# A change to a kernel

A Trainium2 kernel in raw Bass for eight cores. Each change is traced through the code before it is run; then its result is given, and at the end why.

## The inputs

From the reference program:

~~~python
kernel_name = 'mk_vit_tower_d4_tok_img256_r4_0267ca'
~~~

The reference program's inputs, by name, type and shape, before any split over the cores:

~~~text
x: float32 [2, 64, 128, 64]
L0_tok_W: float32 [64, 1152]
L0_attn_W: float32 [64, 64]
L0_ffn_gate_w: float32 [64, 16]
L0_ffn_gate_b: float32 [16]
L0_ffn_w1: float32 [16, 64, 128]
L0_ffn_w2: float32 [16, 64, 128]
L0_ffn_w3: float32 [16, 128, 64]
L1_attn_ln1_g: float32 [64]
L1_attn_ln1_b: float32 [64]
L1_attn_qkv_w: float32 [64, 192]
L1_attn_qkv_b: float32 [192]
L1_attn_bias_table: float32 [1023]
L1_attn_scale: float32 []
L1_attn_proj_w: float32 [64, 64]
L1_attn_proj_b: float32 [64]
L1_attn_ln2_g: float32 [64]
L1_attn_ln2_b: float32 [64]
L1_ffn_router_w: float32 [8, 64]
L1_ffn_w1: float32 [8, 64, 64]
L1_ffn_b1: float32 [8, 64]
L1_ffn_w2: float32 [8, 64, 64]
L1_ffn_b2: float32 [8, 64]
L2_attn_Wq: float32 [4, 64, 64]
L2_attn_Wk: float32 [4, 64, 64]
L2_attn_Wv: float32 [4, 64, 64]
L2_attn_Wo: float32 [4, 64, 64]
L2_attn_bo: float32 [4, 64]
L2_attn_ln1_g: float32 [4, 64]
L2_attn_ln1_b: float32 [4, 64]
L2_attn_W1: float32 [4, 64, 256]
L2_attn_b1: float32 [4, 256]
L2_attn_W2: float32 [4, 256, 64]
L2_attn_b2: float32 [4, 64]
L2_attn_ln2_g: float32 [4, 64]
L2_attn_ln2_b: float32 [4, 64]
L2_ffn_router_w1: float32 [64, 32]
L2_ffn_router_b1: float32 [32]
L2_ffn_router_w2: float32 [32, 6]
L2_ffn_router_b2: float32 [6]
L2_ffn_expert_w1: float32 [6, 64, 64]
L2_ffn_expert_b1: float32 [6, 64]
L2_ffn_expert_w2: float32 [6, 64, 64]
L2_ffn_expert_b2: float32 [6, 64]
L2_ffn_expert_w3: float32 [6, 64, 64]
L2_ffn_expert_b3: float32 [6, 64]
L3_attn_WQ: float32 [64, 512]
L3_attn_WK: float32 [64, 512]
L3_attn_WV: float32 [64, 512]
L3_attn_Wout: float32 [512, 64]
L3_attn_bout: float32 [64]
L3_ffn_sW1: float32 [64, 64]
L3_ffn_sb1: float32 [64]
L3_ffn_sW2: float32 [64, 128]
L3_ffn_sb2: float32 [128]
L3_ffn_sW3: float32 [128, 64]
L3_ffn_sb3: float32 [64]
L3_ffn_eW1: float32 [4, 64, 128]
L3_ffn_eb1: float32 [4, 128]
L3_ffn_eW2: float32 [4, 128, 64]
L3_ffn_eb2: float32 [4, 64]
L3_ffn_eW3: float32 [4, 64, 64]
L3_ffn_eb3: float32 [4, 64]
L3_ffn_gW: float32 [64, 4]
L3_ffn_gb: float32 [4]
~~~

## The kernel

This version passes the check below. Parts that the changes do not touch are left out, as marked.

~~~python
from contextlib import ExitStack
import numpy as np
import concourse.bass as bass
from concourse import mybir
F32 = mybir.dt.float32
F32R = mybir.dt.float32r
U32 = mybir.dt.uint32
ACT = mybir.ActivationFunctionType
ALU = mybir.AluOpType
AX = mybir.AxisListType
P = 128
CORES, BATCHES = 8, 2
SHARES = CORES // BATCHES
C, TIME, V = 64, 128, 64
D = 64
# ... lines 16 to 19 left out
BANK = 512
G = N // BANK
# ... lines 22 to 24 left out
FREQ = 2 * (PATCH // 2 + 1)
TAP_FEATURES = P // FREQ
# ... lines 27 to 29 left out
E0, H0 = 16, 128
# ... lines 31 to 35 left out
QT = TPG // 2
AHEAD = 2
# ... lines 38 to 127 left out
        self.sem, self.base = nc.alloc_semaphore(name), 0
# ... lines 129 to 138 left out
        self.nc, self.ctx, self.counters, self.named = nc, ctx, {}, {}
        self.full, self.row = full_layout(), row_layout()
        self.early, self.mid, self.late = split_layout_early(), split_layout_mid(), split_layout_late()
    def sb(self, name, shape, dt=F32, ctx=None):
        self.named[name] = self.named.get(name, 0) + 1
        if self.named[name] > 1:
            name = f"{name}_{self.named[name]}"
        return (ctx or self.ctx).enter_context(self.nc.sbuf_tensor(name, shape, dt))
# ... lines 147 to 150 left out
    def w(self, name):
        return self.w_full[:, self.full[name]]
# ... lines 153 to 157 left out
def embed_stage(tw, x, wk, early, full, row):
    nc, h, ps = tw.nc, tw.h, tw.ps
    NB = NPATCH + 1
    PARTS = 2
    NI = NPATCH // 2 // PARTS
# ... lines 163 to 169 left out
    with ExitStack() as ctx:
# ... lines 171 to 179 left out
        def _(sp):
            sp.dma_start(wks[:, :], wk).then_inc(wk_landed, 16)
            blocks = x[0].rearrange("c (m u s) v -> u c m (s v)", u=2, s=4)
            first = 2 * NI + 1
# ... lines 184 to 209 left out
        def _(pe):
# ... lines 211 to 223 left out
            for b in range(PARTS):
                pe.wait_ge(x_landed[b], 16 * 2 * (b + 1))
                for k in range(8):
                    hh, s = k // 4, k % 4
                    for par in range(2):
                        first = 2 * NI * b + hh + par
# ... lines 230 to 256 left out
def split_early(tw, pool):
    rest = slice(tw.early["l0_attn"].stop, tw.early.n)
    pool.wait_ge(tw.early_landed, 32)
    pool.tensor_scalar(tw.early_hi[:, rest], tw.early_raw[:, rest], 1.0, 1.0, ALU.mult, ALU.mult).then_inc(tw.early_hi_made, 1)
# ... lines 261 to 264 left out
class Norm:
    def __init__(self, tw, ctx, tpg, twice=False, kind="ln_"):
        self.tw, self.tpg, self.twice, self.begun = tw, tpg, twice, 0
        nt = G * tpg
        self.parts_of, self.xc = tw.sb("ln_parts_of", [P, nt, 6], ctx=ctx), tw.sb("ln_xc", [P, nt, D], ctx=ctx)
        self.spread, self.rstd = tw.sb("ln_spread", [P, nt, 2], ctx=ctx), tw.sb("ln_rstd", [P, nt], ctx=ctx)
# ... lines 271 to 332 left out
    def keep_warm(self, pe, bank, first, products, early=False):
        self.tw.keep_warm(bank, products)
        for s, n in ((self.taken, 1), (self.taken, G), (self.normed, 1))[:2 if early else 3]:
            pe.wait_ge(s.sem, s(first + n))
# ... lines 337 to 351 left out
def norm_stage(tw, src, gamma=None, beta=None, keep=None, turn=True, router=None, load=None, tpg=TPG, norm=None, warm=3):
# ... lines 353 to 357 left out
    W = tpg * P
    IDLE, IDLE_LATE = 1, 5
    with ExitStack() as ctx:
# ... lines 361 to 365 left out
        if load:
            @block.sync
            def _(sp):
                tile, source, landed = load
                sp.dma_start(tile, source).then_inc(landed, 16)
        @block.vector
        def _(dve):
# ... lines 373 to 377 left out
            if turn:
# ... lines 379 to 384 left out
                nc.vector.tensor_copy(tw.xt[:, W * (G - 1):W * G], tw.ps[:, G - 1, 0:W]).then_inc(xt_last.sem, 1)
# ... lines 386 to 388 left out
        def _(act):
            if turn:
# ... lines 391 to 394 left out
                for g in range(G - 1):
                    act.wait_ge(turned.sem, turned(g + 1))
                    nc.scalar.copy(tw.xt[:, W * g:W * (g + 1)], tw.ps[:, g, 0:W]).then_inc(xt_copied.sem, 1)
# ... lines 398 to 404 left out
        if turn:
            @block.tensor
            def _(pe):
# ... lines 408 to 414 left out
                if router:
# ... lines 416 to 421 left out
                    for i in range(AHEAD):
                        router.ups.products(pe, i)
# ... lines 424 to 434 left out
def attention_stage(tw, name, groups, QT, scale, q_hi, q_lo, keys, value, post, bias_strips, finish, out, beside=None,
                    behind=None, following=None, warm=0):
    nc, ps = tw.nc, tw.ps
    UG = 2 * QT
    NG = len(groups)
    U = UG * NG
# ... lines 441 to 444 left out
    o_ready, o_copied, y_ready, y_scaled, inv_ready, y_added = (
        tw.counter(x) for x in ("o_ready", "o_copied", "y_ready", "y_scaled", "inv_ready", "y_added"))
    unscaled = tw.counter("s_unscaled")
    S_BANK, T_BANK, O_BANK = 0, 4, 6
    n_add = 2 if finish != "store" else 0
    with ExitStack() as ctx:
        prob = tw.sb(name + "_prob", [P, 2, N], ctx=ctx)
        prob_t = tw.sb(name + "_prob_t", [P, 2, 2, NT, Q], ctx=ctx)
        nmax = tw.sb(name + "_nmax", [P, U], ctx=ctx)
        raw_max = tw.sb(name + "_raw_max", [P, U], ctx=ctx)
# ... lines 455 to 464 left out
        def _(pe):
            for i in range(U + 2 * UG + 5):
                if i < U:
                    g, j, nt = parts(i)
                    _, q0, k0, _ = groups[g]
# ... lines 470 to 474 left out
                    for mh in range(2):
                        for k, q in enumerate((q_hi, q_lo)):
                            mm = nc.tensor.matmul(ps[:, S_BANK + 2 * (i % 2) + mh, :],
                                                  q(g, j)[:, q0[j] + nt * P:q0[j] + nt * P + P],
                                                  keys[:, k0[j] + mh * BANK:k0[j] + mh * BANK + BANK],
                                                  start=(k == 0), stop=(k == 1))
                    mm.then_inc(s_ready.sem, 1)
                if 2 <= i < U + 2:
# ... lines 483 to 494 left out
                if 0 <= g < NG:
                    members = groups[g][0]
# ... lines 497 to 516 left out
        def _(act):
            for i in range(U + 2 * UG + 5):
                if 2 <= i < U + 2:
# ... lines 520 to 529 left out
                if i < U:
# ... lines 531 to 534 left out
                    source = ps[:, S_BANK + 2 * (i % 2):S_BANK + 2 * (i % 2) + 2, :].rearrange("p a b -> p (a b)")
                    if bias_strips is not None:
                        source = logits[:, i % 2, :]
                    nc.scalar.activation(prob[:, i % 2, :], source, ACT.Exp, bias=nmax[:, i:i + 1], scale=scale,
# ... lines 539 to 546 left out
        def _(dve):
            for i in range(U + 2 * UG + 5):
                if i < U:
                    g, j, nt = parts(i)
                    dve.wait_ge(s_ready.sem, s_ready(i + 1))
                    source = ps[:, S_BANK + 2 * (i % 2):S_BANK + 2 * (i % 2) + 2, :].rearrange("p a b -> p (a b)")
                    if bias_strips is not None:
                        qt = groups[g][3] + QT * j + nt
# ... lines 555 to 558 left out
                        nc.vector.tensor_tensor_reduce(
                            logits[:, i % 2, :], source, bias_strips[:, qt, :], 1.0, -3.0e38,
                            ALU.add, ALU.max, raw_max[:, i:i + 1]).then_inc(biased.sem, 1)
                        dve.wait_ge(biased.sem, biased(i + 1))
                        nc.vector.tensor_scalar(nmax[:, i:i + 1], raw_max[:, i:i + 1], -1.0, None, ALU.mult)\
                            .then_inc(maxed.sem, 1)
                    elif scale == 1.0:
                        nc.vector.tensor_reduce(nmax[:, i:i + 1], source, AX.X, ALU.max, negate=True)\
                            .then_inc(maxed.sem, 1)
                    else:
                        nc.vector.tensor_reduce(raw_max[:, i:i + 1], source, AX.X, ALU.max, negate=True)\
                            .then_inc(unscaled.sem, 1)
                        dve.wait_ge(unscaled.sem, unscaled(i + 1))
                        nc.vector.tensor_scalar(nmax[:, i:i + 1], raw_max[:, i:i + 1], scale, None, ALU.mult)\
                            .then_inc(maxed.sem, 1)
                if bias_strips is None and 2 <= i < U + 2:
# ... lines 575 to 586 left out
                if s == 0 and g == NG - 1 and following:
                    if n_add:
                        dve.wait_ge(y_added.sem, y_added(n_add))
# ... lines 590 to 592 left out
                if s == 0 and 0 <= g < NG:
                    dve.wait_ge(y_ready.sem, y_ready(g + 1))
                    dve.wait_ge(inv_ready.sem, inv_ready(g + 1))
                    if g >= 2 and n_add:
                        dve.wait_ge(y_added.sem, y_added(n_add * (g - 1)))
                    rows = ps[:, O_BANK + g % 2, 0:Q].rearrange("p (n e) -> p n e", n=UG)
                    if finish == "store":
                        for j in range(2):
                            ins = nc.vector.tensor_tensor(
                                out(g, j), ps[:, O_BANK + g % 2, 0:Q].rearrange("p (n j e) -> p n j e", n=QT, j=2)[:, :, j],
                                wide(inv[:, g, :, j], D), ALU.mult)
                        ins.then_inc(y_scaled.sem, 1)
                        behind.finish(dve, g, y_scaled)
                    else:
                        nc.vector.tensor_tensor(y_sb[:, g % 2].rearrange("p n j e -> p (n j) e"), rows,
                                                wide(inv[:, g].rearrange("p n j -> p (n j)"), D), ALU.mult)\
                            .then_inc(y_scaled.sem, 1)
        @block.gpsimd
        def _(pool):
# ... lines 612 to 615 left out
            for g in range(NG if n_add else 0):
                pool.wait_ge(y_scaled.sem, y_scaled(g + 1))
                for j in range(2):
                    if g or j:
                        pool.wait_ge(y_added.sem, y_added(2 * g + j))
                    pool.tensor_tensor(out(g, j), out(g, j), y_sb[:, g % 2, :, j, :], ALU.add)\
                        .then_inc(y_added.sem, 1)
                if following and g == 0:
                    following.begin_root(pool)
    for s in (s_ready, maxed, p_ready, pt_first, pt_second):
        s.passed(U)
    if scale != 1.0:
        unscaled.passed(U)
    if bias_strips is not None:
        biased.passed(U)
    p_turned.passed(2 * U)
    for s in (o_ready, o_copied, y_ready, y_scaled, inv_ready):
        s.passed(NG)
    y_added.passed(n_add * NG)
def project_stage(tw, jobs, values=None):
    nc, ps = tw.nc, tw.ps
    made, hi_made, lo_made = (tw.counter(x) for x in ("pj_made", "pj_hi", "pj_lo"))
    values_made, copied_act, copied_dve = (tw.counter(x) for x in ("vl_made", "vl_act", "vl_dve"))
    if values:
        value_parts, cols, value_dst, value_bias = values
        PER_BANK = BANK // cols
# ... lines 642 to 644 left out
    assert NV <= 8 and sum(job[3] == "keys" for job in jobs) <= 2
    act_values = [v for v in range(NV) if value_bias is None and (v % 2 == 0 or v == NV - 1)]
    dve_values = [v for v in range(NV) if v not in act_values]
    with ExitStack() as ctx:
        high = tw.sb("key_high", [P, 2, BANK], ctx=ctx)
# ... lines 650 to 654 left out
        def _(pe):
            for n, (weights, col, bias, kind, dst) in enumerate(jobs):
                wait_bank_free(pe, n)
                width = BANK // len(weights)
# ... lines 659 to 719 left out
class Router:
    def __init__(self, tw, experts, gate, bias, second_softmax, selectors, ups, next_func=None, hidden=None, tpg=TPG):
        self.tw, self.E, self.gate, self.bias, self.second = tw, experts, gate, bias, second_softmax
        self.selectors, self.ups, self.next_func, self.hidden = selectors, ups, next_func, hidden
# ... lines 724 to 735 left out
        tw, E, nt = self.tw, self.E, self.nt
# ... lines 737 to 750 left out
        self.both = tw.sb("rt_both", [P, nt, E], ctx=ctx)
# ... lines 752 to 756 left out
    def score(self, pe, g):
        nc, tw = self.tw.nc, self.tw
        if self.hidden:
# ... lines 760 to 765 left out
            groups = [g - 1] * (g > 0) + [g] * (g == G - 1)
        else:
            groups = [g]
        for q in groups:
            if self.hidden:
                pe.wait_ge(self.hidden_kept.sem, self.hidden_kept(q + 1))
            source = self.rh if self.hidden else tw.xt
            gates = self.gate if self.split else (self.gate,)
            for t in range(self.tpg * q, self.tpg * q + self.tpg):
                for k, gate in enumerate(gates):
                    mm = nc.tensor.matmul(self.logits[q][:, t % self.tpg, :], source[:, t * P:(t + 1) * P], gate,
                                          start=(k == 0), stop=(k == len(gates) - 1))
            mm.then_inc(self.made.sem, 1)
    def keep_warm(self, pe, bank, products):
        self.tw.keep_warm(bank, products)
        for step in range(2, self.LAST - 1, 2):
            pe.wait_ge(self.step.sem, self.after(step, G - 1))
            self.tw.keep_warm(bank, products)
    def turn(self, pe):
        nc, tw = self.tw.nc, self.tw
# ... lines 786 to 791 left out
    def exponentials(self, act):
        nc, tw = self.tw.nc, self.tw
# ... lines 794 to 800 left out
        for b in range(G):
            act.wait_ge(self.step.sem, self.after(self.GAP, b))
            out, source = (self.ebelow, self.below) if self.second else (self.e2, self.gap)
            nc.scalar.activation(out[:, half(b)], source[:, half(b)], ACT.Exp).then_inc(self.ex.sem, 1)
# ... lines 805 to 810 left out
        for i in range(AHEAD):
            self.ups.activate(act, i)
        for g in range(1, G, 2):
            act.wait_ge(self.turned.sem, self.turned(g + 1))
            nc.scalar.copy(tw.ct[:, self.w * g:self.w * g + self.w], tw.ps[:, self.TURN + g, 0:self.w])
    def clear(self, pool):
        pool.memset(self.lg[:, :, :], -3.0e38).then_inc(self.cleared.sem, 1)
        pool.memset(self.cp[:, :, :, :], 0.0).then_inc(self.cleared.sem, 1)
        pool.tensor_scalar(self.selectors[:, :, :], wide(self.tw.w("expert_rows")[:, 0:self.E], self.selectors.shape[2]),
                           1.0, 1.0, ALU.mult, ALU.mult)
    def choose(self, dve):
        nc, tw, E = self.tw.nc, self.tw, self.E
# ... lines 823 to 826 left out
        lg, top, idx, idf, wt, hit, c2, both, cp = (self.lg, self.top, self.idx, self.idf, self.wt, self.hit, self.c2,
                                                    self.both, self.cp)
# ... lines 829 to 857 left out
        assert taken[0] == self.GAP
# ... lines 859 to 865 left out
        if self.second:
# ... lines 867 to 872 left out
            for b in range(G):
                wait_step(b, 7)
                done(b, nc.vector.scalar_tensor_tensor(out=self.share[:, half(b)], in0=self.ebelow[:, half(b), E],
                                                       scalar=-1.0, in1=self.sm[:, half(b)], op0=ALU.add, op1=ALU.mult))
            assert taken[0] == self.SHARE
# ... lines 878 to 889 left out
        for b in range(G):
            wait_step(b, hits + 2)
            done(b, nc.vector.tensor_tensor(wt[:, half(b), 1], self.e2[:, half(b)], wt[:, half(b), 0], ALU.mult))
        for b in range(G):
            wait_step(b, hits + 3)
            for k in range(2):
                ins = nc.vector.tensor_tensor(c2[:, half(b), k], hit[:, half(b), k], wide(wt[:, half(b), k], E), ALU.mult)
# ... lines 897 to 906 left out
        assert taken[0] == taken[1] == self.LAST
        for g in range(0, G, 2):
            dve.wait_ge(self.turned.sem, self.turned(g + 1))
            nc.vector.tensor_copy(tw.ct[:, self.w * g:self.w * g + self.w], tw.ps[:, self.TURN + g, 0:self.w])
# ... lines 911 to 919 left out
class SwigluUps:
    def __init__(self, tw, ctx):
        self.tw = tw
        self.up, self.silu, self.up2, self.gated = (
            tw.counter(x) for x in ("x0_up", "x0_silu", "x0_up2", "x0_gated"))
        self.silus = tw.sb("x0_silus", [P, 2, BANK], ctx=ctx)
    def products(self, pe, i):
        nc, tw = self.tw.nc, self.tw
        t, e = i // E0, i % E0
        for k, name, read, made in ((0, "l0_w1", self.silu, self.up), (2, "l0_w2", self.gated, self.up2)):
            first = tw.early[name].start + e * H0
            if i >= 2:
                pe.wait_ge(read.sem, read(i - 1))
            for n, part in enumerate((tw.early_hi, tw.early_lo)):
                mm = nc.tensor.matmul(tw.ps[:, k + i % 2, :], part[:, first:first + H0],
                                      tw.xt[:, t * BANK:(t + 1) * BANK], start=(n == 0), stop=(n == 1))
            mm.then_inc(made.sem, 1)
# ... lines 937 to 941 left out
class PairUps:
    def __init__(self, tw, ctx, pairs, w1, b1, func, two_layers, shared=None, tpg=TPG):
        self.tw, self.pairs, self.w1, self.b1, self.func, self.shared = tw, pairs, w1, b1, func, shared
        self.units, self.width = pairs + (1 if shared else 0), tpg * P
        self.up, self.act1, self.mid_ready, self.hid_ready = (
            tw.counter(x) for x in ("xp_up", "xp_act1", "xp_mid", "xp_hidden"))
        self.read = self.mid_ready if two_layers else self.hid_ready
        self.hidden = tw.sb("xp_a1", [P, 2, 2, self.width], ctx=ctx)
    def is_shared(self, u):
        return u % self.units == self.pairs
    def products(self, pe, i):
        nc, tw, W = self.tw.nc, self.tw, self.width
        t = i // self.units
        if i >= 2:
            pe.wait_ge(self.act1.sem, self.act1(i - 1))
        weights = self.shared["w1"] if self.is_shared(i) else self.w1(i % self.units)
        for k, parts in enumerate(weights if isinstance(weights, list) else [weights]):
            for n, part in enumerate(parts):
                mm = nc.tensor.matmul(tw.ps[:, 2 * (i % 2) + k, 0:W], part, tw.xt[:, t * W:(t + 1) * W],
                                      start=(n == 0), stop=(n == 1))
        mm.then_inc(self.up.sem, 1)
    def activate(self, act, i):
        act.wait_ge(self.up.sem, self.up(i + 1))
        if i >= 2:
            act.wait_ge(self.read.sem, self.read(i - 1))
        for k, b in enumerate([self.shared["b1"]] if self.is_shared(i) else self.b1(i % self.units)):
            ins = self.tw.nc.scalar.activation(self.hidden[:, i % 2, k, :], self.tw.ps[:, 2 * (i % 2) + k, 0:self.width],
                                               self.func, bias=b)
        ins.then_inc(self.act1.sem, 1)
def swiglu_experts_stage(tw, h, ups, later, following):
    nc, ps = tw.nc, tw.ps
    U = G * E0
# ... lines 974 to 983 stand in the diff
        block = ctx.enter_context(nc.Block())
        @block.sync
        def _(sp):
            for raw, (src, _, _) in zip(raws, later):
                for half in range(2):
                    sp.dma_start(raw[64 * half:64 * half + 64, :], src).then_inc(tw.later_landed, 16)
        @block.gpsimd
        def _(pool):
            pool.wait_ge(tw.later_landed, 32 * len(later))
            for n, (raw, (_, hi, lo)) in enumerate(zip(raws, later)):
                pool.tensor_scalar(hi[:, :], raw[:, :], 1.0, 1.0, ALU.mult, ALU.mult).then_inc(tw.later_hi, 1)
# ... lines 995 to 997 left out
            for n in range(2 * LAYERS):
                first, last = ("l2_w1", "l2_w1") if n % 2 else ("l2_k", "l2_qv")
                cols = slice(tw.mid[f"{first}{n // 2}"].start, tw.mid[f"{last}{n // 2}"].stop)
                gamma = tw.w("l2_ln_g")[:, n:n + 1]
                if n:
                    pool.wait_ge(tw.gamma_lo, n)
                pool.tensor_scalar(gained[:, :], tw.mid_raw[:, cols], gamma, 1.0, ALU.mult, ALU.mult)\
                    .then_inc(tw.gamma_in, 1)
                pool.wait_ge(tw.gamma_in, n + 1)
                pool.tensor_scalar(tw.mid_hi[:, cols], gained[:, :], 1.0, 1.0, ALU.mult, ALU.mult).then_inc(tw.gamma_hi, 1)
                pool.wait_ge(tw.gamma_hi, n + 1)
                pool.tensor_tensor(tw.mid_lo[:, cols], gained[:, :], tw.mid_hi[:, cols].bitcast(F32), ALU.subtract)\
                    .then_inc(tw.gamma_lo, 1)
# ... lines 1011 to 1034 stand in the diff
                                              tw.w("fold"), start=True, stop=True)
                    mm.then_inc(y_ready.sem, 1)
        @block.scalar
        def _(act):
            for i in range(U + 4):
                if AHEAD <= i < U:
                    ups.activate(act, i)
                t = (i - 2) // E0 - 1
                if (i - 2) % E0 == 0 and 0 <= t < G:
                    act.wait_ge(down.sem, down(E0 * (t + 1)))
                    nc.scalar.copy(yt[:, t % 2, :], ps[:, Y + t % 2, :]).then_inc(y_copied.sem, 1)
        @block.vector
        def _(dve):
            for i in range(U + 4):
                if i < U:
                    dve.wait_ge(silu.sem, silu(i + 1))
                    dve.wait_ge(up2.sem, up2(i + 1))
                    nc.vector.tensor_tensor(gt[:, i % 2, :], silus[:, i % 2, :], ps[:, 2 + i % 2, :], ALU.mult)\
# ... lines 1053 to 1061 stand in the diff
                    if t == G - 1:
                        dve.wait_ge(y_added.sem, y_added(1))
                        following.begin(dve, h)
                    dve.wait_ge(y_ready.sem, y_ready(t + 1))
                    rows = h[:, TPG * t:TPG * t + TPG, :]
                    nc.vector.tensor_tensor(rows, rows, ps[:, Y + t % 2, 0:TPG * D].rearrange("p (k d) -> p k d", d=D),
                                            ALU.add).then_inc(y_added.sem, 1)
    for s in (up, up2, spread, silu, gated, hid_ready, down):
        s.passed(U)
    for s in (y_copied, y_ready, y_added):
        s.passed(G)
def pair_experts_stage(tw, h, ups, mid, w3, b3, extra, following=None, groups=G, tpg=TPG):
# ... lines 1074 to 1086 stand in the diff
        MID, LAG = 5, (1 if mid is not None else 0)
        def spread_bank(u):
            return 4 if mid is not None else 4 + u % 2
        @block.tensor
        def _(pe):
            for i in range(U + 4):
                if AHEAD <= i < U:
                    ups.products(pe, i)
                u = i - 1
                if mid is not None and 0 <= u < U:
                    pe.wait_ge(act1.sem, act1(u + 1))
                    if u >= 1:
                        if is_shared(u - 1):
                            pe.wait_ge(hid_ready.sem, hid_ready(u))
                        else:
                            pe.wait_ge(act2.sem, act2(routed_to[u - 1]))
                    if is_shared(u):
                        mm = nc.tensor.matmul(ps[:, MID, 0:W], shared["w2"], a1[:, u % 2, 0, :], start=True, stop=True)
                    else:
                        ms = mid[0](u % NS)
                        if isinstance(ms, list):
                            for k, m in enumerate(ms):
                                mm = nc.tensor.matmul(ps[64 * k:64 * k + 64, MID, 0:W], m, a1[:, u % 2, k, :],
                                                      start=True, stop=True)
# ... lines 1111 to 1126 stand in the diff
                    cols = slice(t * W, (t + 1) * W)
                    nc.tensor.matmul(ps[:, spread_bank(u), 0:W],
                                     tw.sel64[:, 2 * q:2 * q + 2, :].rearrange("p a b -> p (a b)"),
                                     tw.ct[:, cols], start=True, stop=True).then_inc(tw.spread_ready.sem, 1)
                t = (i - 3) // NS - 1
                if (i - 3) % NS == 0 and 0 <= t < groups:
                    pe.wait_ge(y_copied.sem, y_copied(t + 1))
                    for k in range(tpg):
                        dst = ps[:, Y + t % 2, k * D:(k + 1) * D]
                        nc.tensor.matmul(dst, yt[:, t % 2, k * P:(k + 1) * P], tw.w("fold"), start=True, stop=False)
                        c = t * W + k * P
                        mm = nc.tensor.matmul(dst, tw.ct[:, c:c + P].bitcast(F32), b3, start=False, stop=True)
                    mm.then_inc(y_ready.sem, 1)
        @block.scalar
        def _(act):
            for i in range(U + 4):
                if AHEAD <= i < U:
                    ups.activate(act, i)
                u = i - 1
                if mid is not None and 0 <= u < U and not is_shared(u):
                    act.wait_ge(mid_ready.sem, mid_ready(u + 1))
                    if u >= 2:
                        act.wait_ge(hid_ready.sem, hid_ready(u - 1))
                    nc.scalar.activation(a2[:, u % 2, :], ps[:, MID, 0:W], ACT.Relu, bias=mid[1](u % NS))\
                        .then_inc(act2.sem, 1)
                t = (i - 2) // NS - 1
                if (i - 2) % NS == 0 and 0 <= t < groups:
                    act.wait_ge(down.sem, down(NS * (t + 1)))
                    nc.scalar.copy(yt[:, t % 2, :], ps[:, Y + t % 2, 0:W]).then_inc(y_copied.sem, 1)
        @block.vector
        def _(dve):
# ... lines 1158 to 1168 stand in the diff
                            dve.wait_ge(act1.sem, act1(u + 1))
                        else:
# ... lines 1171 to 1177 stand in the diff
                    if t == groups - 1 and following:
                        dve.wait_ge(y_added.sem, y_added(1))
                        following.begin(dve, h)
                    rows = h[:, tpg * t:tpg * t + tpg, :]
                    if extra is not None:
                        nc.vector.tensor_tensor(rows, rows, extra(t), ALU.add).then_inc(y_kept.sem, 1)
                        dve.wait_ge(y_kept.sem, y_kept(t + 1))
                    dve.wait_ge(y_ready.sem, y_ready(t + 1))
                    nc.vector.tensor_tensor(rows, rows, ps[:, Y + t % 2, 0:tpg * D].rearrange("p (k d) -> p k d", d=D),
                                            ALU.add).then_inc(y_added.sem, 1)
        if following:
# ... lines 1189 to 1191 left out
    for s in (up, act1, hid_ready, down):
        s.passed(U)
    if mid is not None:
        mid_ready.passed(U)
        act2.passed(groups * pairs)
    tw.spread_ready.passed(groups * pairs)
    for s in (y_copied, y_ready, y_added):
        s.passed(groups)
    if extra is not None:
        y_kept.passed(groups)
def encoder_layers_stage(tw, x, h, matrices, norm, following):
    nc, ps = tw.nc, tw.ps
# ... lines 1204 to 1231 left out
    with ExitStack() as ctx:
        sb = lambda name, shape: tw.sb("en_" + name, shape, ctx=ctx)
        normed, pair = sb("normed", [P, NT, D]), sb("pair", [P, NT, 2 * D])
        ek, ekt, values = sb("ek", [P, G, BANK]), sb("ekt", [P, NT, D]), sb("values", [P, NT, D])
# ... lines 1236 to 1241 left out
        hid = sb("hid", [P, G, 2, BANK])
# ... lines 1243 to 1245 left out
        qv_row = tw.sb("en_qv_row", [1, 2, BANK], F32R, ctx=ctx)
        block = ctx.enter_context(nc.Block())
        @block.vector
        def _(dve):
# ... lines 1250 to 1256 left out
            nc.vector.tensor_scalar(ones[:, :], tw.w("ident")[0:1, :], 0.0, 1.0, ALU.mult, ALU.add)
# ... lines 1258 to 1271 left out
            for m in range(2 * LAYERS):
# ... lines 1273 to 1290 left out
                if which:
                    dve.wait_ge(turned.sem, turned(G * m + 2))
                    nc.vector.tensor_copy(tw.xt[:, BANK:2 * BANK], ps[:, TURN + 1, :]).then_inc(xt_second.sem, 1)
# ... lines 1294 to 1311 left out
                nc.vector.tensor_scalar(kn[:, :], km[:, 0:1], km[:, 1:2], scale, ALU.min, ALU.mult)\
# ... lines 1313 to 1333 left out
                nc.vector.tensor_tensor(cms[:, :, :], rows_over(ps[0:D, CTX, 0:D], 2),
                                        rows_over(tw.w("head_mask")[0:D, 0:D], 2), ALU.mult).then_inc(ctx_masked.sem, 1)
# ... lines 1336 to 1350 left out
        def _(act):
# ... lines 1352 to 1354 left out
            def copy_xt(m, b):
                act.wait_ge(turned.sem, turned(G * m + b + 1))
                nc.scalar.copy(tw.xt[:, b * BANK:(b + 1) * BANK], ps[:, TURN + b, :]).then_inc(xt_copied.sem, 1)
# ... lines 1358 to 1360 left out
            for m in range(2 * LAYERS):
# ... lines 1362 to 1370 left out
                if which:
                    copy_xt(m, 0)
                    high(m, 1)
                    for b in range(G):
                        for c in range(2):
                            act.wait_ge(up_made.sem, up_made(2 * (r + b) + c + 1))
                            nc.scalar.activation(hid[:, b, c, :], ps[:, KEYS + 2 * b + c, :], ACT.Gelu,
# ... lines 1378 to 1405 left out
        def _(pool):
            pool.memset(cw_block[:, :], 0.0).then_inc(cleared.sem, 1)
            norm.roots(pool)
            for m in range(2 * LAYERS):
# ... lines 1410 to 1420 left out
                for b in range(0 if which else G):
                    pool.wait_ge(q_inv.sem, q_inv(G * layer + b + 1))
                    pool.tensor_tensor(by_head(qn[:, tiles(b), :]), by_head(qe[:, tiles(b), :]),
                                       over_head(qiv[:, b, :]), ALU.mult).then_inc(q_normed.sem, 1)
            following.begin_root(pool)
        @block.tensor
        def _(pe):
# ... lines 1428 to 1442 left out
            for layer in range(LAYERS):
# ... lines 1444 to 1449 left out
                def make_keys(b):
                    pe.wait_ge(xt_copied.sem, xt_copied(3 * layer + b + 1))
                    for k, which in enumerate((tw.mid_hi, tw.mid_lo)):
                        mm = nc.tensor.matmul(ps[:, KEYS + b, :], part(which, f"l2_k{layer}"),
                                              tw.xt[:, b * BANK:(b + 1) * BANK], start=(k == 0), stop=(k == 1))
                    mm.then_inc(k_made.sem, 1)
                def make_queries_values(b):
                    for t in range(TPG):
                        for k, which in enumerate((tw.mid_hi, tw.mid_lo)):
                            mm = nc.tensor.matmul(ps[:, QV + b, t * P:(t + 1) * P],
                                                  tw.xt[:, b * BANK + t * P:b * BANK + (t + 1) * P],
# ... lines 1461 to 1514 left out
                if layer == 0:
                    matrices.products(pe)
                norm.keep_warm(pe, TURN, 2 * r + 2 * G, 4, True)
                def make_hidden(b, c):
                    for k, which in enumerate((tw.mid_hi, tw.mid_lo)):
                        mm = nc.tensor.matmul(ps[:, KEYS + 2 * b + c, :], which[:, w1.start + c * P:w1.start + (c + 1) * P],
                                              tw.xt[:, b * BANK:(b + 1) * BANK], start=(k == 0), stop=(k == 1))
# ... lines 1522 to 1534 left out
                for b in range(G):
                    pe.wait_ge(gelu_made.sem, gelu_made(2 * (r + b) + 2))
                    for t in range(TPG):
                        for c in range(2):
                            mm = nc.tensor.matmul(ps[:, OUT + b, t * D:(t + 1) * D], hid[:, b, c, t * P:(t + 1) * P],
# ... lines 1540 to 1542 left out
class NormedBranch:
    def __init__(self, tw, ctx, x, scale, shift, gamma, beta, h):
        self.tw, self.x, self.scale, self.shift, self.gamma, self.beta, self.h = tw, x, scale, shift, gamma, beta, h
# ... lines 1546 to 1549 left out
    def finish(self, dve, g, made):
        nc, norm, t, x, h = self.tw.nc, self.norm, self.half(g), self.x, self.h
        dve.wait_ge(made.sem, made(g + 1))
        nc.vector.scalar_tensor_tensor(out=x[:, t, :], in0=x[:, t, :], scalar=self.scale,
                                       in1=rows_over(self.shift, TPG), op0=ALU.mult, op1=ALU.add)\
# ... lines 1555 to 1571 left out
class ScoreMatrices:
    def __init__(self, tw, qk, a_raw, a_hi, a_lo):
        self.tw, self.qk, self.a_raw, self.a_hi, self.a_lo = tw, qk, a_raw, a_hi, a_lo
# ... lines 1575 to 1577 left out
    def products(self, pe):
        nc, qk = self.tw.nc, self.qk
        pe.wait_ge(self.tw.qk_landed, 16)
        for hd in range(HEADS):
            r = slice(64 * (hd % 2), 64 * (hd % 2) + 64)
            mm = nc.tensor.matmul(self.tw.ps[:, 2 + hd % 2, hd // 2 * P:(hd // 2 + 1) * P],
                                  qk[r, 0, hd // 2, :], qk[r, 1, hd // 2, :], start=True, stop=True)
        mm.then_inc(self.made.sem, 1)
    def wait_taken(self, pe):
        pe.wait_ge(self.hi_made.sem, self.hi_made(self.BANKS))
    def high(self, act):
        nc = self.tw.nc
        act.wait_ge(self.made.sem, self.made(1))
        for k in range(self.BANKS):
            source = self.tw.ps[:, 2 + k, :].rearrange("p (m c) -> p m c", c=P)
            nc.scalar.copy(self.a_raw[:, k::2, :], source).then_inc(self.kept.sem, 1)
            nc.scalar.copy(self.a_hi[:, k::2, :], source).then_inc(self.hi_made.sem, 1)
# ... lines 1595 to 1600 left out
def vit_tower_kernel(nc, x, wk, early, mid, late, full, row, toeplitz, qk, out):
    with ExitStack() as ctx:
        tw = Tower(nc, ctx)
        tw.ps = ctx.enter_context(nc.psum_tensor("ps", [P, 8, BANK], F32))
        h = tw.h = tw.sb("h", [P, NT, D])
        tw.xt = tw.sb("xt", [P, N], F32R)
        tw.w_full = tw.sb("w_full", [P, tw.full.n])
        tw.w_row = tw.sb("w_row", [P, tw.row.n])
        tw.idle = tw.sb("idle", [P, BANK], F32R)
        tw.minus_half = tw.sb("minus_half", [P, NT])
        tw.late_hi = tw.sb("late_hi", [P, tw.late.n], F32R)
        tw.late_lo = tw.sb("late_lo", [P, tw.late.n], F32R)
        tw.early_landed, tw.full_landed, tw.row_landed, tw.later_landed, tw.later_hi, tw.strips_landed, tw.out_landed = (
            nc.alloc_semaphore(name) for name in ("early_landed", "full_landed", "row_landed", "later_landed",
                                                  "later_hi", "strips_landed", "out_landed"))
        tw.spread_ready = tw.counter("xp_spread")
# ... lines 1617 to 1619 left out
        tw.later_lo, tw.gamma_in, tw.gamma_hi, tw.gamma_lo = (
            nc.alloc_semaphore(name) for name in ("later_lo", "gamma_in", "gamma_hi", "gamma_lo"))
        tw.early_hi_made = nc.alloc_semaphore("early_hi_made")
        tw.bias_added = nc.alloc_semaphore("bias_added")
        tw.qk_landed = nc.alloc_semaphore("qk_landed")
# ... lines 1625 to 1630 left out
        tw.xn = tw.sb("xn", [P, NT, D], ctx=mids)
        tw.mid_hi = tw.sb("mid_hi", [P, tw.mid.n], F32R, ctx=mids)
        tw.mid_lo = tw.sb("mid_lo", [P, tw.mid.n], F32R, ctx=mids)
        tw.mid_raw = tw.sb("mid_raw", [P, tw.mid.n], ctx=mids)
        MID, LATE = (tw.mid_hi, tw.mid_lo), (tw.late_hi, tw.late_lo)
        with ExitStack() as l0:
# ... lines 1637 to 1639 left out
            with ExitStack() as at:
# ... lines 1641 to 1646 left out
                for g in range(G):
                    cols = slice(g * BANK, (g + 1) * BANK)
                    jobs.append(([parts(EARLY, tw.early, "l0_attn")], g * BANK, None, "queries", (qh[:, cols], ql[:, cols])))
                project_stage(tw, jobs)
                groups = [((0, 0), [g * BANK, g * BANK + QT * P], [0, 0], 2 * QT * g) for g in range(G)]
                attention_stage(tw, "a0", groups, QT, 1.0 / 8.0, lambda g, j: qh, lambda g, j: ql, tw.xt,
# ... lines 1653 to 1655 left out
            tw.ct = tw.sb("ct0", [P, N], F32R, ctx=l0)
            tw.sel128 = tw.sb("sel128", [P, E0, H0], F32R, ctx=l0)
            ups = SwigluUps(tw, l0)
            norm_stage(tw, h, router=Router(tw, E0, parts(EARLY, tw.early, "l0_gate"), tw.r("l0_gate_b"), False,
                                            tw.sel128, ups, ACT.Silu), norm=norm_r0)
            swiglu_experts_stage(tw, h, ups, [(mid, tw.mid_hi, tw.mid_lo), (late, tw.late_hi, tw.late_lo)], norm_l1)
        with ExitStack() as l1:
# ... lines 1663 to 1671 left out
            for g in range(G):
                cols = slice(g * BANK, (g + 1) * BANK)
                jobs.append(([parts(MID, tw.mid, "l1_q")], g * BANK, tw.w("l1_qb"), "queries", (qh[:, cols], ql[:, cols])))
                jobs.append(([parts(MID, tw.mid, "l1_k")], g * BANK, tw.w("l1_kb"), "keys", (kk[:, cols],)))
            project_stage(tw, jobs, (parts(MID, tw.mid, "l1_v"), D, lambda tiles: vt[:, tiles, :], tw.r("l1_vb")))
            groups = [((0, 0), [g * BANK, g * BANK + QT * P], [0, 0], 2 * QT * g) for g in range(G)]
            branch = NormedBranch(tw, l1, ob, tw.r("l1_scale"), tw.r("l1_proj_b"), tw.r("l1_ln2_g"), tw.r("l1_ln2_b"), h)
            attention_stage(tw, "a1", groups, QT, 1.0, lambda g, j: qh, lambda g, j: ql, kk,
# ... lines 1680 to 1685 left out
        with ExitStack() as f1:
            tw.ct = tw.sb("ct1", [P, N], F32R, ctx=f1)
            tw.sel64 = tw.sb("sel64_1", [P, E1, D], F32R, ctx=f1)
            w1 = tw.mid["l1_w1"].start
            ups = PairUps(tw, f1, E1 // 2, lambda q: tuple(p[:, w1 + q * P:w1 + (q + 1) * P] for p in MID),
                          lambda q: [tw.w("l1_b1")[:, q:q + 1]], ACT.Gelu, False)
            norm_stage(tw, h, keep=tw.xn, router=Router(tw, E1, parts(MID, tw.mid, "l1_gate"), None, False,
                                                        tw.sel64, ups, ACT.Gelu),
                       load=(qk_rows[:, :, :, :].rearrange("p a k c -> p (a k c)"), qk, tw.qk_landed), norm=norm_r1)
            pair_experts_stage(tw, h, ups, None, lambda q: tw.w("l1_w2")[:, q * D:(q + 1) * D], tw.w("l1_b2"),
# ... lines 1696 to 1699 left out
        with ExitStack() as f2:
            tw.ct = tw.sb("ct2", [P, N], F32R, ctx=f2)
            tw.sel64 = tw.sb("sel64_2", [P, E2, D], F32R, ctx=f2)
            w1e = tw.mid["l2_e1"].start
            ups = PairUps(tw, f2, E2 // 2, lambda q: tuple(p[:, w1e + q * P:w1e + (q + 1) * P] for p in MID),
                          lambda q: [tw.w("l2_eb1")[:, q:q + 1]], ACT.Relu, True)
            norm_stage(tw, h, router=Router(tw, E2, tw.w("l2_rw2"), tw.r("l2_rb2"), True, tw.sel64, ups,
                                            hidden=(*parts(MID, tw.mid, "l2_router"), tw.w("l2_rb1"))),
                       norm=norm_r2)
            pair_experts_stage(
                tw, h, ups, (lambda q: tw.w("l2_e2")[:, q * P:(q + 1) * P], lambda q: tw.w("l2_eb2")[:, q:q + 1]),
# ... lines 1711 to 1713 left out
        tw.xn = tw.sb("xn3", [P, NT, D])
        with ExitStack() as l3:
# ... lines 1716 to 1724 left out
            groups = [((2 * k, 2 * k + 1), [0, 0], [0, 0], 0) for k in range(pairs)]
# ... lines 1726 to 1731 left out
            attention_stage(tw, "a3", groups, NTO, float(1.0 / np.sqrt(D / HEADS).astype(np.float32)),
# ... lines 1733 to 1736 left out
        with ExitStack() as f3:
# ... lines 1738 to 1740 left out
            shared = dict(w1=parts(LATE, tw.late, "l3_s1"), b1=tw.w("l3_sb1"), w2=tw.w("l3_s2"), b2=tw.w("l3_sb2"),
                          w3=tw.w("l3_s3"))
            ups = PairUps(
# ... lines 1744 to 1791 left out
def lay_out(i):
# ... lines 1793 to 1797 left out
    spread = np.zeros((TAP_FEATURES, FREQ, 2, TAP_FEATURES, 2, 4), np.float32)
# ... lines 1799 to 1865 left out
def kernel(**inputs):
# ... lines 1867 to 1869 left out
    shared = lay_out(given)
    own = []
    for core in range(CORES):
# ... lines 1873 to 1883 left out
~~~

## The check

Each version is built for the chip and then run in the instruction-level simulator with its race detector on. The run must end, and the outputs must be finite and agree with the reference within bounds. A version can fail by a data race, a semaphore race, a deadlock, NaN or inf, wrong values, a read of memory that it has not written, or a refusal by the build. The simulator fills memory that was never written with NaN and refuses most reads of bytes that still belong to an earlier tile. The race detector takes semaphore waits and drains, with what follows from them, as order. Queue order serves between TensorE's matmuls and transposes, except in the row-tile case below; on another engine it does not order a compute instruction's write after an earlier compute instruction's read, whatever the distance. It also counts as data races, when nothing orders them, two engines on one PSUM bank and 32-partition quadrant, reads included; two matmuls from different row tiles of one tiling mode into one bank and quadrant; and two Pool instructions in which different Q7 cores both read or both write the same 16 partitions, the cores being counted from each operand's start partition. A wait on an engine's compute instruction covers its earlier compute instructions. Most reads of SBUF or PSUM bytes last written under another tensor's name are refused, padding included.

## Change 1, to the kernel above

~~~diff
--- before.py
+++ after.py
@@ -974,10 +974,11 @@
     up, up2, silu, gated, silus = ups.up, ups.up2, ups.silu, ups.gated, ups.silus
     hid_ready, down, spread = (tw.counter(x) for x in ("x0_hidden", "x0_down", "x0_spread"))
     y_copied, y_ready, y_added = (tw.counter(x) for x in ("x_ycopied", "x_yready", "x_yadded"))
-    Y = 6
+    Y, HIDS = 6, 4
+    assert E0 % 2 == 0
     with ExitStack() as ctx:
         gt = tw.sb("x0_gt", [P, 2, BANK], ctx=ctx)
-        hid = tw.sb("x0_hid", [P, 2, BANK], ctx=ctx)
+        hid = tw.sb("x0_hid", [P, HIDS, BANK], ctx=ctx)
         yt = tw.sb("x0_yt", [P, 2, BANK], ctx=ctx)
         raws = [tw.mid_raw, tw.sb("late_raw", [P, tw.late.n], ctx=ctx)]
         gained = tw.sb("gained", [P, 2 * P], ctx=ctx)
@@ -1011,24 +1012,33 @@
             following.begin_root(pool)
         @block.tensor
         def _(pe):
-            for i in range(U + 4):
-                if AHEAD <= i < U:
-                    ups.products(pe, i)
-                u = i - 2
-                if 0 <= u < U:
-                    t, e = u // E0, u % E0
-                    pe.wait_ge(hid_ready.sem, hid_ready(u + 1))
-                    if e == 0 and t >= 2:
+            def spread_weights(i):
+                t, e = i // E0, i % E0
+                if i >= 2:
+                    pe.wait_ge(hid_ready.sem, hid_ready(i - 1))
+                nc.tensor.matmul(ps[:, 4 + i % 2, :], tw.sel128[:, e, :], tw.ct[:, t * BANK:(t + 1) * BANK],
+                                 start=True, stop=True).then_inc(spread.sem, 1)
+            for u in range(AHEAD):
+                spread_weights(u)
+            for first in range(0, U + 2, 2):
+                for i in (first + 2, first + 3):
+                    if i < U:
+                        ups.products(pe, i)
+                for i in (first + 2, first + 3):
+                    if i < U:
+                        spread_weights(i)
+                t = first // E0
+                if first < U:
+                    pe.wait_ge(hid_ready.sem, hid_ready(first + 2))
+                    if first % E0 == 0 and t >= 2:
                         pe.wait_ge(y_added.sem, y_added(t - 1))
-                    half = 64 * (e % 2)
-                    nc.tensor.matmul(ps[half:half + 64, Y + t % 2, :], tw.w("l0_w3")[:, e * D:(e + 1) * D],
-                                     hid[:, u % 2, :], start=(e < 2), stop=(e >= E0 - 2)).then_inc(down.sem, 1)
-                if i < U:
-                    t, e = i // E0, i % E0
-                    nc.tensor.matmul(ps[:, 4 + i % 2, :], tw.sel128[:, e, :], tw.ct[:, t * BANK:(t + 1) * BANK],
-                                     start=True, stop=True).then_inc(spread.sem, 1)
-                t = (i - 3) // E0 - 1
-                if (i - 3) % E0 == 0 and 0 <= t < G:
+                    for u in (first, first + 1):
+                        e = u % E0
+                        half = 64 * (e % 2)
+                        nc.tensor.matmul(ps[half:half + 64, Y + t % 2, :], tw.w("l0_w3")[:, e * D:(e + 1) * D],
+                                         hid[:, u % HIDS, :], start=(e < 2), stop=(e >= E0 - 2)).then_inc(down.sem, 1)
+                t = first // E0 - 1
+                if first % E0 == 0 and 0 <= t < G:
                     pe.wait_ge(y_copied.sem, y_copied(t + 1))
                     for k in range(TPG):
                         mm = nc.tensor.matmul(ps[:, Y + t % 2, k * D:(k + 1) * D], yt[:, t % 2, k * P:(k + 1) * P],
@@ -1053,9 +1063,9 @@
                         .then_inc(gated.sem, 1)
                     dve.wait_ge(gated.sem, gated(i + 1))
                     dve.wait_ge(spread.sem, spread(i + 1))
-                    if i >= 2:
-                        dve.wait_ge(down.sem, down(i - 1))
-                    nc.vector.tensor_tensor(hid[:, i % 2, :], gt[:, i % 2, :], ps[:, 4 + i % 2, :], ALU.mult)\
+                    if i >= HIDS:
+                        dve.wait_ge(down.sem, down(i - HIDS + 1))
+                    nc.vector.tensor_tensor(hid[:, i % HIDS, :], gt[:, i % 2, :], ps[:, 4 + i % 2, :], ALU.mult)\
                         .then_inc(hid_ready.sem, 1)
                 t = (i - 3) // E0 - 1
                 if (i - 3) % E0 == 0 and 0 <= t < G:
@@ -1074,13 +1084,14 @@
     nc, ps = tw.nc, tw.ps
     pairs, shared, is_shared, NS, W = ups.pairs, ups.shared, ups.is_shared, ups.units, ups.width
     U = groups * NS
+    assert groups <= 2
     up, act1, mid_ready, hid_ready, a1 = ups.up, ups.act1, ups.mid_ready, ups.hid_ready, ups.hidden
     act2, down = (tw.counter(x) for x in ("xp_act2", "xp_down"))
     y_copied, y_ready, y_added, y_kept = (tw.counter(x) for x in ("x_ycopied", "x_yready", "x_yadded", "xp_kept"))
-    Y = 6
+    Y, HIDS = 6, 4
     with ExitStack() as ctx:
         a2 = tw.sb("xp_a2", [P, 2, W], ctx=ctx)
-        hid = tw.sb("xp_hid", [P, 2, W], ctx=ctx)
+        hid = tw.sb("xp_hid", [P, HIDS, W], ctx=ctx)
         yt = tw.sb("xp_yt", [P, 2, W], ctx=ctx)
         block = ctx.enter_context(nc.Block())
         routed_to = [sum(not is_shared(v) for v in range(u + 1)) for u in range(U)]
@@ -1111,16 +1122,15 @@
                         else:
                             mm = nc.tensor.matmul(ps[:, MID, 0:W], ms, a1[:, u % 2, 0, :], start=True, stop=True)
                     mm.then_inc(mid_ready.sem, 1)
-                u = i - 2
-                if 0 <= u < U:
-                    t, q = u // NS, u % NS
-                    pe.wait_ge(hid_ready.sem, hid_ready(u + 1))
-                    if q == 0 and t >= 2:
-                        pe.wait_ge(y_added.sem, y_added(t - 1))
-                    half = 64 * (q % 2)
-                    w = shared["w3"] if is_shared(u) else w3(q)
-                    nc.tensor.matmul(ps[half:half + 64, Y + t % 2, 0:W], w, hid[:, u % 2, :],
-                                     start=(q < 2), stop=(q >= NS - 2)).then_inc(down.sem, 1)
+                last = i - 2
+                if 0 <= last < U and (last % 2 == 1 or last == U - 1):
+                    pe.wait_ge(hid_ready.sem, hid_ready(last + 1))
+                    for u in range(last - last % 2, last + 1):
+                        t, q = u // NS, u % NS
+                        half = 64 * (u % 2)
+                        w = shared["w3"] if is_shared(u) else w3(q)
+                        nc.tensor.matmul(ps[half:half + 64, Y + t % 2, 0:W], w, hid[:, u % HIDS, :],
+                                         start=(q < 2), stop=(q >= NS - 2)).then_inc(down.sem, 1)
                 u = i - LAG
                 if 0 <= u < U and not is_shared(u):
                     t, q = u // NS, u % NS
@@ -1158,11 +1168,11 @@
             for i in range(U + 5):
                 u = i - 1
                 if 0 <= u < U:
-                    if u >= 2:
-                        dve.wait_ge(down.sem, down(u - 1))
+                    if u >= HIDS:
+                        dve.wait_ge(down.sem, down(u - HIDS + 1))
                     if is_shared(u):
                         dve.wait_ge(mid_ready.sem, mid_ready(u + 1))
-                        nc.vector.tensor_scalar(hid[:, u % 2, :], ps[:, MID, 0:W], shared["b2"], 0.0, ALU.add,
+                        nc.vector.tensor_scalar(hid[:, u % HIDS, :], ps[:, MID, 0:W], shared["b2"], 0.0, ALU.add,
                                                 ALU.max).then_inc(hid_ready.sem, 1)
                     else:
                         if mid is None:
@@ -1171,7 +1181,7 @@
                             dve.wait_ge(act2.sem, act2(routed_to[u]))
                         dve.wait_ge(tw.spread_ready.sem, tw.spread_ready(routed_to[u]))
                         source = a1[:, u % 2, 0, :] if mid is None else a2[:, u % 2, :]
-                        nc.vector.tensor_tensor(hid[:, u % 2, :], source, ps[:, spread_bank(u), 0:W], ALU.mult)\
+                        nc.vector.tensor_tensor(hid[:, u % HIDS, :], source, ps[:, spread_bank(u), 0:W], ALU.mult)\
                             .then_inc(hid_ready.sem, 1)
                 t = (i - 4) // NS - 1
                 if (i - 4) % NS == 0 and 0 <= t < groups:
~~~

### Trace

1. Hunks in order.
 - Swiglu head: `HIDS = 4`, an assert on `E0`, and `x0_hid` grows from 2 to 4 slots.
 - Swiglu tensor queue: spread matmuls move into `spread_weights` (banks 4 and 5, `spread`). Down products go in pairs (banks 6 and 7, `down`), and the fold moves to `first % E0 == 0`.
 - Swiglu vector queue: `hid[:, i % HIDS]`, wait `down(i - HIDS + 1)`.
 - Pair head: assert `groups <= 2`, and `xp_hid` gets 4 slots.
 - Pair tensor queue: the down product and its `hid_ready` wait run only for odd `last` or `last == U - 1`; the half comes from `u % 2`; the `y_added` wait is gone.
 - Pair vector queue: `down(u - HIDS + 1)` and `u % HIDS`, in three places.

2. Sizes. `prob` is `[P, 2, N]`, and each of its slots takes two banks of 512, so N = 1024 and G = 2. In swiglu, U = 32. Each enlarged `hid` adds at most 2 × 512 × 4 = 4096 bytes per partition. The total SBUF sum cannot be formed, because many allocations are left out.

3. Swiglu, spread banks. Could `spread_weights(i)` overwrite a bank still being read? The vector engine reads bank `4 + i % 2` in unit i. `spread_weights(2)` waits `hid_ready(1)`, so unit 0 is done. `spread_weights(17)` waits `hid_ready(16)`, so unit 15 is done. `spread_weights(31)` waits `hid_ready(30)`, so unit 29 is done. Each is exactly the previous reader of that bank. Closed by `pe.wait_ge(hid_ready.sem, hid_ready(i - 1))`.

4. Swiglu, `hid` slots. Unit 4 writes slot 0 after `down(1)`, so down product 0 has read it. Unit 31 writes slot 3 after `down(28)`, which covers unit 27, the previous user of slot 3. The down pair at `first` waits `hid_ready(first + 2)`, so both slots are written first.

5. Swiglu, `gt`. Its write at unit i follows the `hid` read of unit i-2 on the same vector queue, where queue order alone does not serve. At unit i-1 the queue waits `gated(i)`, an increment by a vector instruction later than that read. A wait on it covers the earlier ones, so this closes.

6. Swiglu, progress. At `first` = 0, `products(2)` and `products(3)` need silu and gated counts up to 2. Those come from units 0 and 1, and `spread_weights(0)` and `(1)` have already been issued for them. Unit f+1 needs `down(f - 2)`, issued in an earlier pair. At `first` = 16, the fold for t = 0 waits `y_copied(1)`. The scalar queue makes that at i = 18 after `down(16)`, and unit 15's product was issued at `first` = 14. The vector queue waits for `y_ready(1)` at i = 19, after its unit 19; by then `spread_weights(19)` precedes the fold. At `first` = 32, t = 1: `y_copied(2)` comes from scalar i = 34 and `y_ready(2)` is used at vector i = 35. No cycle.

7. Swiglu, accumulation. e = 0 starts partitions 0-63 and e = 1 starts 64-127 of bank `Y + t % 2`. The Trainium skill's PSUM page says that `first_mm` clears bits only in the quadrants written, so the two halves stay apart. Both have the same row tile (K = 128). This stage looks sound.

8. Pair stage, half from `u % 2`. If NS is odd, the halves swap in the second group. q = 0 and q = 1 are still consecutive u, so each half gets one start, and later products add to a started half. The fold matmul reads all 128 rows of `yt`, whichever half a product used. The value of `groups` for the third call is left out. The removed `y_added` wait applied only to t >= 2, which the assert excludes.

9. Pair stage, fold order. The fold for t runs at i = NS(t+1)+3. The last unit of that group is issued at i = NS(t+1)+1, or at i = NS(t+1)+2 when its index is even and not U - 1. Both precede the fold.

10. Pair stage, `hid` slots and progress. Unit u waits `down(u - 3)`, covering unit u-4. That product is issued by tensor iteration u-1 at the latest and needs nothing later than unit u-3. Closed.

11. Pair stage, spread bank. The old down block waited `hid_ready(u + 1)` on every iteration, immediately before the spread matmul. What orders the spread now? The spread branch is `u = i - LAG`, `if 0 <= u < U and not is_shared(u):`, `t, q = ...`, `cols = ...`, then the matmul into `ps[:, spread_bank(u), 0:W]`. The hunk ends at `t, q`, and the printed text continues at `cols`. The branch has no wait of its own.

12. First call, `mid` is None: LAG = 0 and the bank is `4 + u % 2`. By hand:
 - i = 0: spread 0 goes into bank 4. i = 1: spread 1 goes into bank 5.
 - i = 2: `products(2)` waits only `act1(1)`, writing bank 0. `last` = 0 is even and not U - 1, so there is no `hid_ready` wait. Spread 2 then goes into bank 4.
 - Vector unit 0 waits `act1(1)` and `spread_ready(1)`, then multiplies `a1[:, 0, 0, :]` by `ps[:, 4, 0:W]` into `hid` slot 0.
 Nothing makes spread 2 wait for `hid_ready(1)`. Could `act1(1)` imply it? Activation 0 precedes the vector read and waits on no read, so it does not.

13. A middle trip, u = 4: iteration 3 (`last` = 1) waited `hid_ready(2)`. At iteration 4, `products(4)` waits `act1(3)`. Activation 2 waits `hid_ready(1)`. `last` = 2 is even. Unit 2's read of bank 4 is therefore unordered with spread 4 into bank 4. For odd u, for example 3, `last` = 1 waits `hid_ready(2)` and covers unit 1. Only even units are exposed.

14. With `mid` given: LAG = 1 and the bank is always 4. At i = 2, the mid matmul for unit 1 waits `act1(2)` and `act2(1)`, neither a vector event. `last` = 0 gives no wait, and spread 1 overwrites bank 4, which unit 0 may still be reading. The same fault appears there, with a one-unit distance.

15. Forecast. The swiglu rewrite carries its own `hid_ready` wait and should hold. The pair rewrite drops that wait on even `last` while its spread matmul still relied on it. The first expected failure is in the second layer's experts: tensor write of spread 2 against vector read of unit 0, both on bank 4 in all quadrants. The missing order holds on every schedule, so the detector should report a data race. Wrong values are a consequence that depends on timing. A space refusal remains a small unknown.

Verdict before the run: it fails with a data race (chance of passing: 3 in 100).

### Result

The version failed with a data race.

~~~text
PsumBankConflict: PSUM bank conflict (core 0): DVE READ(ps) and the earlier PE WRITE(ps) both use PSUM bank 4, partitions 0-31, and nothing orders them: the earlier instruction is PE instruction #718 and engine DVE is only synchronized with PE instructions through #714.
Prior Instruction I-2305 :  PE Matmult out=[dt.float32@ps_set+2048:[[4096, 128], [1, 512]]] in=[dt.float32r@ct1_set:[[1024, 128], [1, 512]], dt.float32r@sel64_1_set+256:[[512, 128], [1, 128]]] start_tensor_calc=True stop_tensor_calc=True tile_size=(128, 128) tile_position=(0, 0)  update:S[xp_spread]++1
Current Instruction I-2384 : DVE TensorTensor wait:S[xp_spread]>=1 out=[dt.float32@xp_hid_set:[[2048, 128], [1, 512]]] in=[dt.float32@xp_a1_set:[[2048, 128], [1, 512]], dt.float32@ps_set+2048:[[4096, 128], [1, 512]]] op=AluOpType.mult  update:S[xp_hidden]++1
~~~

## Trying a fix

Step 12 found it: the PE write at `sel64_1_set+256` is spread 2 (q = 2), and `xp_hid_set` slot 0 marks the vector read of unit 0, both on bank 4. The spread branch must wait for `hid_ready(i - 1)`, which also covers the one-bank case of step 14.

~~~diff
--- before.py
+++ after.py
@@ -1134,4 +1134,6 @@
                 u = i - LAG
                 if 0 <= u < U and not is_shared(u):
+                    if i >= 2:
+                        pe.wait_ge(hid_ready.sem, hid_ready(i - 1))
                     t, q = u // NS, u % NS
                     cols = slice(t * W, (t + 1) * W)
~~~

With LAG = 0 the wait covers unit u - 2, and with LAG = 1 unit u - 1: the last reader of the bank in both. Unit i - 2 needs its own spread, issued earlier, and at most `down(i - 5)`, also issued, so no cycle arises. The paired products stay. The patch adds no space. The remaining risk is a fault in the later pair calls, whose arguments are partly left out. Chance of passing: 93 in 100.

The patched version passed the check.

The run bears out the cause, in simulation only, as the patched version was not run on a chip. The patch cures the fault and keeps the paired products and four `hid` slots. It gives up letting an even-`last` spread run ahead of the vector read. With LAG = 1 after a shared unit, the bank's last reader is earlier than unit u - 1, so "in both" above is too wide there; the wait still covers that reader. Waiting before the parity test would also do.

## Why change 1 failed

The PSUM page of the Trainium skill gives the rule: two engines on one bank and quadrant need an order. Before the change, the down block's wait on `hid_ready` stood just before the spread on the same tensor queue. It protected the bank, although it was written for the down product.

A chip is exposed too. An overlap raises `PSUM_COLLISION`, and an early spread 2 hands unit 0 the wrong weights. Whether the timing meets it is not run.

The trace in hindsight. Step 12 decided it. One phrase is too wide. Step 11 says the old block waited "on every iteration", but `if 0 <= u < U` with `u = i - 2` limits it to i = 2 to U + 1. All bank reuse falls inside that range, so the conclusion stands.

Step 14's exposure with `mid` given follows from the code, though the message names only the first call. The space doubt of steps 2 and 15 rested on left-out allocations; the run settles it, since the build was accepted. The patched version also leaves the swiglu rewrite unchanged and passes, as step 15 expected of that part.

To carry over. When a consumer block with a wait is made to run on fewer iterations, check each later instruction on that queue that reuses a buffer and may have relied on that wait. Compare what the remaining waits cover with the last reader of its buffer, here a PSUM bank, on the iterations now skipped.
